# A change to a kernel

A Trainium2 kernel in raw Bass. Each change is traced through the code before it is run; then its result is given, and at the end why.

## The inputs

From the reference program:

~~~python
kernel_name = 'mk_flamingo_gated_d2_seqx_r4_ec4d10'
~~~

The reference program's inputs, by name, type and shape:

~~~text
x: float32 [4, 1024, 256]
ctx_1024: float32 [4, 77, 256]
mask_BxSxS2_bk0: bool [4, 1024, 77]
mask_1x1xSxS2_bk0: bool [1, 1, 1024, 77]
g_xattn: float32 [2]
g_ffn: float32 [2]
L0_xattn_Wq: float32 [256, 256]
L0_xattn_Wk: float32 [256, 256]
L0_xattn_Wv: float32 [256, 256]
L0_ffn_A: float32 [6, 100, 16]
L0_ffn_B: float32 [6, 16, 256]
L0_ffn_w_gate: float32 [256, 6]
L0_ffn_wt_w: float32 [256, 256]
L0_ffn_wt_b: float32 [256]
L0_ffn_wd_w: float32 [256, 256]
L0_ffn_wd_b: float32 [256]
L0_ffn_scale: float32 [1]
L1_xattn_Wv: float32 [16, 16]
L1_xattn_Wk: float32 [16, 16]
L1_xattn_Wq: float32 [16, 16]
L1_xattn_Wo: float32 [256, 256]
L1_xattn_bo: float32 [256]
L1_ffn_g_info: float32 [12, 2, 256]
L1_ffn_W_qkv: float32 [256, 768]
L1_ffn_W_proj: float32 [256, 256]
L1_ffn_b_proj: float32 [256]
~~~

## The kernel

This version passes the check below. Parts that the changes do not touch are left out, as marked.

~~~python
from contextlib import ExitStack
import numpy as np
import concourse.bass as bass
from concourse import mybir
F32 = mybir.dt.float32
BF16 = mybir.dt.bfloat16
U8 = mybir.dt.uint8
ALU = mybir.AluOpType
ACT = mybir.ActivationFunctionType
AX = mybir.AxisListType.X
B, S, C = 4, 1024, 256
KX = 77
H, D = 16, 16
E, L, R = 6, 100, 16
REG = 5
P = 128
T = B * S
NT = T // P
NC = T // 512
TB = S // P
# ... lines 21 to 27 left out
def build_program(nc, ins, out):
    ctx = ExitStack()
    with ctx:
# ... lines 31 to 34 left out
        X = sb("X", [P, NT, C])
# ... lines 36 to 39 left out
        XNT = R1[:, :].rearrange("p (j t) -> p j t", j=2)
        XN = sb("XN", [P, 2, 4, C])
        stats = sb("stats", [P, NT, 6])
        mv = sb("mv", [P, NT, 2])
        rstd = sb("rstd", [P, NT])
        mhalf = sb("mhalf", [P, NT])
        identF = sb("identF", [P, P])
# ... lines 47 to 49 left out
        ps = ctx.enter_context(nc.psum_tensor("ps", [P, 4096], F32))
        def bank(i, n=1):
            return ps[:, 512 * i:512 * (i + n)]
# ... lines 53 to 70 left out
        ballg, wtT, wdT = wa(0, 204, 2), wa(204, 512, 2), wa(716, 512, 2)
        ballT, wg = ballg[:, :, 0:96], ballg[:, :, 96:102]
        AT, A1x = wa(1228, 100), wa(1328, 98)
        BW = sb("BW", [P, C])
        BWt = sb("BWt", [P, 2, 97])
        wo1 = sb("wo1", [P, 2, C])
        wproj = sb("wproj", [P, 2, C])
        bo1 = sb("bo1", [P, C])
        bp2 = sb("bp2", [P, C])
# ... lines 80 to 90 left out
        s_ks = sem("setup_product")
        s_ksc = sem("setup_copied")
        s_st = sem("stats_done")
        s_ag = sem("aggregated")
# ... lines 95 to 97 left out
        s_xt = sem("chunk_transpose_copied")
# ... lines 99 to 115 left out
        s_e0 = sem("probs0")
# ... lines 117 to 119 left out
        s_x1 = sem("x1_added")
        NB16 = E * R
        OH96 = R3f[:, 0:1568].bitcast(BF16).rearrange("p (i n) -> p i n", i=NT)
        attn = R3f[:, 1568:4768].rearrange("p (i l) -> p i l", i=NT)
        OHT = R4[0:98, 0:2048].bitcast(BF16)
        ysel = R2f[0:NB16, 0:4096]
        yg = R2f[0:NB16 + E, 0:4096]
# ... lines 127 to 132 left out
        eq6 = small[:, 64:256].rearrange("p (i e) -> p i e", e=E)
# ... lines 134 to 139 left out
        s_wf = sem("ffn0_weights_loaded")
        s_fc = sem("ffn0_constants")
        s_xg = sem("gated_ln_added")
        s_gl = sem("gate_logits")
# ... lines 144 to 146 left out
        s_y = sem("y_product")
        s_yc = sem("y_copied")
# ... lines 149 to 165 left out
        XP = nc.dram_tensor("x_parts", (3, C, T), BF16).ap()
        KXP = nc.dram_tensor("ctx_key_parts", (3, C, B * KX), BF16).ap()
# ... lines 168 to 186 left out
        On = R1[:, :].rearrange("p (i c) -> p i c", i=NT)
# ... lines 188 to 239 left out
        QP = nc.dram_tensor("q_parts", (3, B * C, S), BF16).ap()
        KP = nc.dram_tensor("k_parts", (3, B * C, S), BF16).ap()
# ... lines 242 to 247 left out
        V2 = R3[:, :].rearrange("p (u k n) -> p u k n", u=UNITS, k=TB)
# ... lines 249 to 256 left out
        VST = [R5[:, 1024 * n:1024 * n + 1024].rearrange("p (k j d) -> p k j d", k=TB, j=4) for n in range(2)]
# ... lines 258 to 272 left out
        PnT = W[:, 1024:2048].rearrange("p (k n) -> p k n", k=TB)
# ... lines 274 to 404 left out
        USERS = [("score", n) for n in range(4 * SHIFT)]
# ... lines 406 to 424 left out
        def _(sp):
            def load_x(b):
                sp.dma_start(X[:, TB * b:TB * b + TB, :],
# ... lines 428 to 438 left out
            sp.dma_start(wg, ins["w_gate"].rearrange("(j p) n -> p j n", p=P)).then_inc(s_wf, 16)
            sp.dma_start(ballT, ins["ballT"].rearrange("(j p) n -> p j n", p=P)).then_inc(s_wf, 16)
            sp.dma_start(wtT, ins["wtT"].rearrange("(j p) n -> p j n", p=P)).then_inc(s_wf, 16)
            sp.dma_start(wdT, ins["wdT"].rearrange("(j p) n -> p j n", p=P)).then_inc(s_wf, 16)
            sp.dma_start(AT[0:NB16, :], ins["AT"]).then_inc(s_wf, 16)
            sp.wait_ge(s_fc, 2)
            sp.dma_start(A1x[1:L, 0:NB16], ins["A1"][1:L, :]).then_inc(s_wf, 16)
            sp.dma_start(BWt[:, :, 96], ins["wt_b"].rearrange("(j p) -> p j", p=P),
                         allow_slow_non_contiguous=True).then_inc(s_wf, 16)
            sp.dma_start(BW[97:98, :], ins["wd_b"].rearrange("(a n) -> a n", a=1)).then_inc(s_wf, 16)
            sp.dma_start(fscale, ins["scale"].rearrange("(a n) -> a n", a=1).to_broadcast([P, 1])).then_inc(s_wf, 16)
            sp.dma_start(wo1[:, :, :], ins["wo1T"].rearrange("(j p) n -> p j n", p=P)).then_inc(s_w1, 16)
            sp.dma_start(wproj[:, :, :], ins["wproj"].rearrange("(j p) n -> p j n", p=P)).then_inc(s_w1, 16)
            sp.dma_start(bo1[:, :], ins["bo1"].rearrange("(a n) -> a n", a=1).to_broadcast([P, C])).then_inc(s_w1, 16)
            sp.dma_start(bp2[:, :], ins["bproj"].rearrange("(a n) -> a n", a=1).to_broadcast([P, C])).then_inc(s_w1, 16)
# ... lines 454 to 499 left out
            def write_qk(dst, c, filled, written):
                rows = slice(C * (c // 2), C * (c // 2) + C)
# ... lines 502 to 555 left out
            for k in (2, 0, 1, 3):
                for b in range(B):
                    row = TB * (B * k + b)
                    sp.dma_start(CR[k, b].rearrange("g (i n) -> i g n", n=P),
                                 clsT[row:row + TB].unsqueeze(1).to_broadcast([TB, 4, P])
# ... lines 561 to 609 left out
            def store_out(c):
                sp.wait_ge(s_x3, NC + c + 1)
                sp.dma_start(out[c // 2].rearrange("(i p) c -> p i c", p=P)[:, 4 * (c % 2):4 * (c % 2) + 4, :],
                             X[:, 4 * c:4 * c + 4, :]).then_inc(s_out, 16)
# ... lines 614 to 649 left out
        def _(pool):
            pool.memset(identF[:, :], 0.0).then_inc(s_const, 1)
# ... lines 652 to 655 left out
            pool.affine_select(out=identF[:, :], in_=identF[:, :], compare_op=ALU.not_equal, fill=1.0,
                               base=0, pattern=[[-1, P]], channel_multiplier=1).then_inc(s_const, 1)
            pool.wait_ge(s_const, 5)
            pool.tensor_copy(identB[:, :], identF[:, :]).then_inc(s_const, 1)
# ... lines 660 to 664 left out
            def ln_rstd(k, batches=range(B)):
                for b in batches:
                    v = slice(TB * b, TB * b + TB)
                    pool.wait_ge(s_ag, B * k + b + 1)
                    pool.tensor_scalar(rstd[:, v], mv[:, v, 1], LN_EPS, None, ALU.add).then_inc(s_rs, 1)
# ... lines 670 to 675 left out
            for e in range(E):
                pool.memset(wtie[:, e:e + 1], float(E - e)).then_inc(s_fc, 1)
            ln_rstd(1)
            pool.wait_ge(s_fc, 2 + E)
            pool.wait_ge(s_wf, 16 * 9)
            pool.tensor_scalar(AT[0:NB16, :], AT[0:NB16, :], C ** -0.5, None, ALU.mult).then_inc(s_fc, 1)
            pool.memset(tiny, TINY).then_inc(s_v1m, 1)
            pool.wait_ge(s_y, NC)
            pool.wait_ge(s_ks, 9)
# ... lines 685 to 737 left out
            for m in range(2 * UNITS):
# ... lines 739 to 745 left out
                if m in (20, 23, 26, 29):
                    b = (m - 20) // 3
                    pool.wait_ge(s_xn, NC * 2 + 2 * b + 2)
                    xs = X[:, TB * b:TB * b + TB, :]
                    pool.tensor_tensor(xs, xs, bo1[:, :].unsqueeze(1).to_broadcast([P, TB, C]), ALU.add).then_inc(s_xb, 1)
# ... lines 751 to 761 left out
            for b in range(B):
                pool.memset(regm[0:REG, TB * b:TB * b + 1], 1.0).then_inc(s_c2, 1)
# ... lines 764 to 783 left out
            pool.wait_ge(s_vf, NC)
            def stage_values(u, j):
                pool.tensor_copy(VST[j][:, :, :, 0:D].unsqueeze(1),
                                 V2[:, bass.ds(u, 1)].rearrange("p u k (j d) -> p u k j d", j=4)).then_inc(s_vst, 1)
            for j in range(2):
                stage_values(j, j)
            pool.wait_ge(s_vst, 2)
            pool.wait_ge(s_qp, 3 * NC)
            for j in range(2):
                pool.memset(KST[j][NEG_ROW:MAX_ROW + 1], 1.0).then_inc(s_one, 1)
                pool.wait_ge(s_one, j + 1)
            pool.wait_ge(s_gb, 2)
            pool.wait_ge(s_xn, 4 * NC)
            for b in range(B):
                xs = X[:, TB * b:TB * b + TB, :]
                pool.tensor_tensor(xs, xs, bp2[:, :].unsqueeze(1).to_broadcast([P, TB, C]), ALU.add).then_inc(s_xb, 1)
            def divide_out(k, half):
                pool.wait_ge(s_od2[half], 80 * (2 * k + 2))
                pool.wait_ge(s_dd2[half], 48 * (k + 1))
                o = OT2[:, k % 2, k // 2, 512 * half:512 * half + 512]
                pool.tensor_tensor(o, o, Den2[half], ALU.mult).then_inc(s_nd2, 1)
            for u in range(UNITS):
                if u >= 3 and u % 2 == 1:
                    for half in range(2):
                        divide_out((u - 3) // 2, half)
                if u + 2 < UNITS:
                    pool.wait_ge(s_pv2, 2 + 16 * (u + 1))
                    stage_values(u + 2, u % 2)
            for half in range(2):
                divide_out(UNITS // 2 - 1, half)
        @block.scalar
        def _(act):
            for n, (dst, i, rows, cols) in enumerate(
                    [(kT0[:, j, :], 4 + j, P, 308) for j in range(2)]
                    + [(KW0[:, j, :], 6 + j, P, 308) for j in range(2)]):
                act.wait_ge(s_ks, n + 1)
                act.copy(dst, bank(i)[0:rows, 0:cols]).then_inc(s_ksc, 1)
# ... lines 821 to 828 stand in the diff
                    then(c)
            def probs0(b):
                act.wait_ge(s_nb0, 3 * b + 3)
                act.activation(P0[:, b, :], bank(4 + 2 * (b % 2), 2)[0:KX, :], ACT.Exp, bias=nb0[:, b:b + 1],
                               scale=1.0 / 16, accum_out=den0[:, b:b + 1]).then_inc(s_e0, 1)
            def beside_copies(c):
                if c == 1:
                    act.wait_ge(s_g, 32)
                    act.activation(gates[:, :], graw, ACT.Tanh).then_inc(s_gt, 1)
                    act.preload_act_table_set("natural_log_exp_and_others")
# ... lines 839 to 855 stand in the diff
            act.wait_ge(s_k1, 2)
            act.copy(kpart[:, 0], bank(2, 2).rearrange("p (j n) -> p j n", j=2)[:, :, 0:308]).then_inc(s_k1c, 1)
            for c in range(NC):
                act.wait_ge(s_ot, c + 1)
                act.copy(OHT[:, 512 * c:512 * c + 512], bank(4 + c % 2)[0:98, :]).then_inc(s_otc, 1)
            for c in range(NC):
                act.wait_ge(s_am, c + 1)
                for i in range(4):
                    ex = act.activation(attn[:, 4 * c + i, :], bank(4 + c % 2)[:, L * i:L * i + L], ACT.Exp,
                                        bias=amx[:, 4 * c + i, :])
                ex.then_inc(s_ae, 1)
            for c in range(NC):
                act.wait_ge(s_at, c + 1)
                act.copy(aT[:, 512 * c:512 * c + 512], bank(6 + c % 2)[0:L, :]).then_inc(s_atc, 1)
            act.wait_ge(s_atc, NC)
            def exponential(c):
                act.wait_ge(s_dl, c + 1)
                if c >= 3:
                    act.wait_ge(s_x2, c - 2)
                act.activation(comb[:, c % 3], bank(2 * (c % 2), 2), ACT.Exp, scale=fscale).then_inc(s_de, 1)
            def zero_factor(c):
                act.wait_ge(s_de, c + 1)
                if c >= 2:
                    act.wait_ge(s_z2, c - 1)
                act.activation(zfix[c % 2], comb[:, c % 3], ACT.Relu, bias=tiny, scale=-(2.0 ** 127)).then_inc(s_z1, 1)
            def log(c):
                act.wait_ge(s_z2, c + 1)
                act.activation(comb[:, c % 3], comb[:, c % 3], ACT.Ln).then_inc(s_ln, 1)
            def part_h(n, src):
                c = n // 2
                act.wait_ge(s_tr, NC * 2 + half_place(n) + 1)
                if c in (2, 3):
                    act.wait_ge(s_dl, NC)
                elif c >= 4:
                    act.wait_ge(s_pw[c % 2], 16 * (c // 2))
                act.copy(parts_of(c)[:, 0, n % 2], src).then_inc(s_ph, 1)
            def part_m(n):
                act.wait_ge(s_pr, half_place(n) + 1)
                act.copy(parts_of(n // 2)[:, 1, n % 2], xres[:, n // 2 % 2, n % 2]).then_inc(s_pm, 1)
# ... lines 895 to 912 left out
            for j in range(2):
                act.copy(V1a[:, :, 8 * j:8 * j + 8, 0:D],
# ... lines 915 to 920 left out
            def stage_rows1(m):
# ... lines 922 to 924 left out
                act.copy(mrow1[:, m % 2], bank(2)[SR:SR1, :]).then_inc(s_mrs, 1)
            def copy_out1(m):
# ... lines 927 to 929 left out
                act.copy(Oe[:, m % 2], bank(7)).then_inc(s_oc, 1)
# ... lines 931 to 949 left out
            for c in range(NC):
# ... lines 951 to 953 left out
                act.copy(OnT[:, c % 2], bank(2 * (c % 2), 2).rearrange("p (j t) -> p j t", j=2)).then_inc(s_onc, 1)
            def transpose_copy(c):
                act.wait_ge(s_tr, NC * 4 + c + 1)
                act.copy(XNT3[:, :, 512 * c:512 * c + 512],
                         bank(4, 2).rearrange("p (j t) -> p j t", j=2)).then_inc(s_xt, 1)
            def copy_sums(c):
# ... lines 960 to 962 left out
                act.copy(sums, bank(0)).then_inc(s_smc, 1)
            transpose_copy(0)
            for c in range(NC):
# ... lines 966 to 971 left out
                act.copy(PB2[:, c % 2, 0], q).then_inc(s_qh, 1)
# ... lines 973 to 979 left out
                act.copy(PB2[:, c % 2, 1], resQ[:, c % 2]).then_inc(s_qm, 1)
            for c in range(NC):
# ... lines 982 to 986 left out
                act.copy(PB2[:, c % 2, 0], k_pair(c).rearrange("p (j t) -> p j t", j=2)).then_inc(s_kh, 1)
# ... lines 988 to 990 left out
                act.copy(PB2[:, c % 2, 1], resK).then_inc(s_km, 1)
# ... lines 992 to 995 left out
            for b in range(B):
# ... lines 997 to 1004 left out
                act.copy(PnT, bank(6, 2).rearrange("p (k n) -> p k n", k=TB)).then_inc(s_rpc, 1)
# ... lines 1006 to 1015 left out
            def copy_out2(u, half):
# ... lines 1017 to 1019 left out
                act.copy(Oe2[:, half, :], bank(7)).then_inc(s_oe2, 1)
# ... lines 1021 to 1037 left out
        def _(pe):
# ... lines 1039 to 1043 left out
            for j in range(2):
                for i in range(2):
                    mm = pe.matmul(bank(4 + j)[:, 0:308], wk0[:, i, P * j:P * j + P], ctxT[:, i, :],
                                   start=(i == 0), stop=(i == 1))
                mm.then_inc(s_ks, 1)
            pe.wait_ge(s_ksc, 2)
            for j in range(2):
                for i in range(2):
                    mm = pe.matmul(bank(6 + j)[:, 0:308], wq0[:, i, P * j:P * j + P], kT0[:, i, :],
                                   start=(i == 0), stop=(i == 1))
                mm.then_inc(s_ks, 1)
            for n in range(2):
                for b in (2 * n, 2 * n + 1):
                    for i in range(2):
                        mm = pe.matmul(bank(4 + n)[0:KX, C * (b % 2):C * (b % 2) + C],
                                       ctxT[:, i, KX * b:KX * b + KX], wv0[:, i, :],
                                       start=(i == 0 and b % 2 == 0), stop=(i == 1), skip_group_check=True)
                mm.then_inc(s_ks, 1)
            def ln_transposes(k, then=lambda c: None, chunks=range(NC)):
                pe.wait_ge(s_const, 8)
                for c in chunks:
                    pe.wait_ge(s_xn, NC * k + c + 1)
                    if NC * k + c >= 2:
                        pe.wait_ge(s_xt, NC * k + c - 1)
                    for j in range(2):
                        for i in range(4):
                            mm = pe.transpose(bank(2 * (c % 2) + j)[:, P * i:P * i + P],
                                              ln_chunk_buf(c)[:, i, P * j:P * j + P], identF[:, :])
                    mm.then_inc(s_tr, 1)
                    then(c)
            def scores0(b):
                pe.wait_ge(s_xt, 2 * b + 2)
                if b < 2:
                    pe.wait_ge(s_ksc, 6)
                else:
                    pe.wait_ge(s_e0, b - 1)
                for q in range(2):
                    for i in range(2):
                        mm = pe.matmul(bank(4 + 2 * (b % 2) + q)[0:KX, :], KW0[:, i, KX * b:KX * b + KX],
# ... lines 1083 to 1088 stand in the diff
                    pe.wait_ge(s_xt, 6)
                if b == 1:
                    scores0(2)
                    pe.wait_ge(s_x1, 4)
                    ln_transposes(0, chunks=range(6, NC))
# ... lines 1094 to 1143 stand in the diff
            pe.wait_ge(s_bd, 3)
            pe.wait_ge(s_xt, 2 * NC)
            for j in range(2):
                mm = pe.matmul(bank(j)[:, 0:308], bd[:, 1, :], ctxT[:, j, :], start=True, stop=True)
            mm.then_inc(s_k1, 1)
            pe.wait_ge(s_k1c, 1)
            for j in range(2):
                mm = pe.matmul(bank(2 + j)[:, 0:308], bd[:, 2, :], k1T[:, j, :], start=True, stop=True)
            mm.then_inc(s_k1, 1)
            pe.wait_ge(s_gc, 7)
            for c in range(NC):
                if c >= 2:
                    pe.wait_ge(s_otc, c - 1)
                for i in range(4):
                    mm = pe.matmul(bank(4 + c % 2)[0:98, P * i:P * i + P], OH96[:, 4 * c + i, :], identB[:, :],
                                   start=True, stop=True)
                mm.then_inc(s_ot, 1)
            pe.wait_ge(s_otc, NC)
            def token_products(c, i, first):
                t = 512 * c + P * i
                o = bank(2 * (c % 2) + i // 2)[:, C * (i % 2):C * (i % 2) + C]
                if first:
                    for j in range(2):
                        pe.matmul(o, XNT[:, j, t:t + P], wdT[:, j, :], start=(i % 2 == 0 and j == 0), stop=False,
                                  skip_group_check=True)
                    return
                mm = pe.matmul(o, usel[:, t:t + P], BW[0:98, :], start=(c >= 2 and i % 2 == 0), stop=(c < 2),
                               skip_group_check=True)
                if c >= 2:
                    for j in range(2):
                        mm = pe.matmul(o, XNT[:, j, t:t + P], wdT[:, j, :], start=False, stop=(j == 1),
                                       skip_group_check=True)
                return mm
            pe.wait_ge(s_fc, 3 + E)
            for c in range(NC):
                pe.wait_ge(s_ys, c + 1)
                if c >= 2:
                    pe.wait_ge(s_ae, c - 1)
                for i in range(4):
                    t = 512 * c + P * i
                    mm = pe.matmul(bank(4 + c % 2)[:, L * i:L * i + L], ysel[:, t:t + P], AT[0:NB16, :],
                                   start=(i == 0), stop=True, skip_group_check=True)
# ... lines 1186 to 1189 left out
            for c in range(NC):
# ... lines 1191 to 1193 left out
                for i in range(4):
                    mm = pe.transpose(bank(6 + c % 2)[0:L, P * i:P * i + P], attn[:, 4 * c + i, :], identF[:, :])
# ... lines 1196 to 1204 left out
            def transpose_half(n, dst):
                pe.wait_ge(s_xn, NC * 2 + n // 2 + 1)
                for i in range(4):
                    mm = pe.transpose(dst[:, P * i:P * i + P],
                                      ln_chunk_buf(n // 2)[:, i, P * (n % 2):P * (n % 2) + P], identF[:, :])
# ... lines 1210 to 1223 left out
            for j in range(2):
                for b in range(B):
                    mm = pe.matmul(bank(j)[0:KX, P * b:P * b + P], ctxT[:, j, KX * b:KX * b + KX], bd[:, 0, :],
                                   start=(b == 0), stop=True, skip_group_check=True)
# ... lines 1228 to 1240 left out
            def max_product1(u, qs):
                b, hg = u // 4, u % 4
                pe.wait_ge(s_xs[u % 3], 16 * STACK_DMAS * (u // 3 + 1))
                for q in qs:
# ... lines 1245 to 1248 left out
                    pe.matmul(o, mb1[:, P * q:P * q + P], I4, start=True, stop=False, skip_group_check=True)
                    for j in range(4):
                        mm = pe.matmul(o[:, KX * j:KX * j + KX], Xs[u % 3][0:SR, j, P * q:P * q + P],
                                       K1s[0:SR, 4 * hg + j, KX * b:KX * b + KX], start=False, stop=True,
                                       skip_group_check=True)
# ... lines 1254 to 1290 left out
            def out_transposes1(m):
# ... lines 1292 to 1294 left out
                for i in range(4):
                    mm = pe.transpose(bank(3)[:, P * i:P * i + P], Oe[:, m % 2, P * i:P * i + P], identF[:, :])
# ... lines 1297 to 1313 left out
            def transposes1(c):
                if c >= 2:
                    pe.wait_ge(s_onc, c - 1)
                for j in range(2):
                    for i in range(4):
                        mm = pe.transpose(bank(2 * (c % 2) + j)[:, P * i:P * i + P],
                                          On[:, 4 * c + i, P * j:P * j + P], identF[:, :])
# ... lines 1321 to 1325 left out
            for c in range(NC):
# ... lines 1327 to 1333 left out
                for i in range(4):
                    o = bank(4 + 2 * (c % 2) + i // 2)[:, C * (i % 2):C * (i % 2) + C]
                    for j in range(2):
                        mm = pe.matmul(o, OnT[:, c % 2, j, P * i:P * i + P], wo1[:, j, :],
                                       start=(i % 2 == 0 and j == 0), stop=(j == 1), skip_group_check=True)
                mm.then_inc(s_wo, 1)
            def transposes3(c):
# ... lines 1341 to 1343 left out
                else:
                    pe.wait_ge(s_xt, NC * 2 + c)
                for j in range(2):
                    for i in range(4):
                        mm = pe.transpose(bank(4 + j)[:, P * i:P * i + P],
                                          ln_chunk_buf(c)[:, i, P * j:P * j + P], identF[:, :])
# ... lines 1350 to 1361 left out
            def sim_transposes(c):
# ... lines 1363 to 1365 left out
                for i in range(4):
                    mm = pe.transpose(bank(1)[:, P * i:P * i + P], sums[:, P * i:P * i + P], identF[:, :])
                mm.then_inc(s_smt, 1)
            def projection(o, kind, c):
                for j in range(2):
                    for i in range(2):
                        mm = pe.matmul(o[:, 512 * j:512 * j + 512],
                                       wqkv[:, i, C * kind + P * j:C * kind + P * j + P],
                                       XNT3[:, i, 512 * c:512 * c + 512], start=(i == 0), stop=(i == 1))
                mm.then_inc(s_qp, 1)
            def value_projection(c):
                for i in range(4):
                    for j in range(2):
                        mm = pe.matmul(bank(6 + i // 2)[:, C * (i % 2):C * (i % 2) + C],
                                       XNT3[:, j, 512 * c + P * i:512 * c + P * i + P], wqkv[:, j, 2 * C:3 * C],
                                       start=(i % 2 == 0 and j == 0), stop=(j == 1), skip_group_check=True)
# ... lines 1382 to 1393 left out
            def register_transposes(b):
# ... lines 1395 to 1399 left out
                for k in range(TB):
                    mm = pe.transpose(bank(6 + k // 4)[:, P * (k % 4):P * (k % 4) + P], Pn[:, P * k:P * k + P],
                                      identF[:, :])
                mm.then_inc(s_rpt, 1)
            def register_values(b):
                pe.wait_ge(s_rpc, b + 1)
                for k in range(TB):
                    for j in range(2):
                        mm = pe.matmul(bank(6)[64 * j:64 * j + 64, 0:P], PnT[:, k, 64 * j:64 * j + 64],
                                       V2[:, 4 * b + 2 * j:4 * b + 2 * j + 2, k, :],
                                       start=(k == 0), stop=(k == TB - 1))
# ... lines 1411 to 1420 left out
            for c in range(NC):
                if c + 1 < NC:
                    transposes3(c + 1)
                pe.wait_ge(s_xt, NC * 2 + c + 1)
# ... lines 1425 to 1433 left out
            for c in range(NC):
                if c >= 2:
                    pe.wait_ge(s_krs, c - 1)
                else:
                    pe.wait_ge(s_xt, NC * 3)
# ... lines 1439 to 1454 left out
                if c == 3:
                    pe.wait_ge(s_sc2, 9)
                    pe.transpose(bank(0)[0:2, 0:P], mm2, identF[:, :]).then_inc(s_cp, 1)
# ... lines 1458 to 1460 left out
                if c == 5:
                    pe.wait_ge(s_sc2, CLS_DONE - 1)
                    pe.transpose(bank(0)[:, 0:P], cls.rearrange("p k i -> p (k i)"), identF[:, :]).then_inc(s_cp, 1)
# ... lines 1464 to 1468 left out
            def take_third(what, n):
                place = PLACE[what, n]
                if place >= 3:
                    before, i = USERS[place - 3]
                    pe.wait_ge(s_sfree if before == "score" else s_bfree, i + 1)
# ... lines 1474 to 1482 left out
            def max_rows(o, half):
                pe.transpose(o[0:16, 0:P], MX[:, half].rearrange("p j q -> p (j q)"), identF[:, :]).then_inc(s_turn, 1)
            def values2(u, s, j):
# ... lines 1486 to 1489 left out
                for h in range(4):
                    mm = pe.matmul(bank(7)[32 * h:32 * h + 32, :], VST[j][:, k, h, :], PR[:, s % 2, h, :],
                                   start=(k == 0), stop=(k == TB - 1))
# ... lines 1493 to 1540 left out
            def project2(i):
# ... lines 1542 to 1552 left out
                o = bank(2 * (c % 2) + q // 2)[:, C * (q % 2):C * (q % 2) + C]
                for j in range(2):
                    mm = pe.matmul(o, OT2[:, j, c // 2, 512 * (c % 2) + P * q:512 * (c % 2) + P * q + P],
                                   wproj[:, j, :], start=(q % 2 == 0 and j == 0), stop=(j == 1),
                                   skip_group_check=True)
                if q == 3:
                    mm.then_inc(s_wo, 1)
            pe.sem_inc(s_pv2, 2)
            n = 0
            for what, arg in PROLOGUE:
                if what == "register scores":
                    register_scores(arg)
                elif what == "register transposes":
                    register_transposes(arg)
                elif what == "register values":
                    register_values(arg)
                elif what == "register sum":
                    register_sum(arg)
                else:
                    if n == 0:
                        pe.wait_ge(s_krs, NC)
                        pe.wait_ge(s_mst[0], 16 * MSTACK_DMAS)
                    if what == "tile":
                        max_tile(n, arg, 0)
                    else:
                        o = take_pair(n)
                        pe.wait_ge(s_tfree, 16)
                        max_rows(o, arg)
                    n += 1
            pe.wait_ge(s_one, 2)
            pe.wait_ge(s_stk[0], 16 * STACK2_DMAS)
            pe.wait_ge(s_row[0], 16)
            pe.wait_ge(s_rgn, B)
            for i in range(4 * SHIFT):
                scores2(0, i // 4, i % 4, 0)
                if i < LEAD:
                    max_tile(n + i, 32 - LEAD + i, 0)
            pe.wait_ge(s_vst, 1)
            for s in range(SHIFT - 1):
                values2(0, s, 0)
            for u in range(UNITS):
                body_pe(u, u % 2, (u + 1) // 2 + 1, last=u + 1 == UNITS)
            for i in range(14, NT):
# ... lines 1596 to 1612 stand in the diff
                    if NC * k + c >= 2:
                        before = (0, NC, 2 * NC, 4 * NC)[k]
                        halves = 4 if c in (2, 3) else 2 * (c - 1)
                        dve.wait_ge(s_tr, before + (halves if k == 2 and c >= 2 else c - 1))
                    if k == 1 and c >= 2:
                        dve.wait_ge(s_xg, c - 1)
                    for i in range(4):
                        ins_ = dve.tensor_scalar(ln_chunk_buf(c)[:, i, :], X[:, 4 * c + i, :],
                                                 mv[:, 4 * c + i, 0:1], rstd[:, 4 * c + i:4 * c + i + 1],
                                                 ALU.subtract, ALU.mult)
                    ins_.then_inc(s_xn, 1)
                    then(c)
            def stats0(b):
                dve.wait_ge(s_x[b], 16)
                for i in range(TB * b, TB * b + TB):
                    dve.bn_stats(stats[:, i, :], X[:, i, :]).then_inc(s_st, 1)
                for i in range(TB * b, TB * b + TB):
                    dve.wait_ge(s_st, i + 1)
                    ins_ = dve.bn_aggr(mv[:, i, :], stats[:, i, :])
                ins_.then_inc(s_ag, 1)
            def maximum0(b):
                sc = bank(4 + 2 * (b % 2), 2)[0:KX, :]
                dve.wait_ge(s_s0, b + 1)
                dve.copy_predicated(sc, M0[:, b, :], masked.to_broadcast([KX, S])).then_inc(s_nb0, 1)
                dve.wait_ge(s_nb0, 3 * b + 1)
                dve.tensor_reduce(mx0[:, b:b + 1], sc, AX, ALU.max).then_inc(s_nb0, 1)
                dve.wait_ge(s_nb0, 3 * b + 2)
                dve.tensor_scalar(nb0[:, b:b + 1], mx0[:, b:b + 1], -1.0 / 16, None, ALU.mult).then_inc(s_nb0, 1)
            def scale_values0(b):
                dve.wait_ge(s_e0, b + 1)
                dve.reciprocal(rd0[:, b:b + 1], den0[:, b:b + 1]).then_inc(s_rd0, 1)
                dve.wait_ge(s_rd0, b + 1)
                dve.tensor_scalar(V0s[:, b, :], V0[:, b, :], rd0[:, b:b + 1], gates[0:KX, 0:1],
                                  ALU.mult, ALU.mult).then_inc(s_v0, 1)
            stats0(0)
            stats0(1)
            ln_chunks(0, range(2), lambda c: None)
            stats0(2)
            stats0(3)
            ln_chunks(0, range(2, 4), lambda c: None)
            dve.wait_ge(s_const, 8)
            dve.wait_ge(s_m0, 64)
            dve.wait_ge(s_gt, 1)
            maximum0(0)
            ln_chunks(0, range(4, 6), lambda c: None)
# ... lines 1658 to 1681 stand in the diff
                                  w16[:, i, :].unsqueeze(1).to_broadcast([P, 8, 16]),
                                  blk[:, :].unsqueeze(2).to_broadcast([P, 8, 16]), ALU.mult).then_inc(s_bd, 1)
            G = bank(7)[:, 0:E * NT].rearrange("p (i e) -> p i e", e=E)
            dve.wait_ge(s_fc, 2 + E)
            dve.wait_ge(s_gl, NC)
            dve.tensor_reduce(gmx, G, AX, ALU.max).then_inc(s_gc, 1)
            dve.wait_ge(s_gc, 1)
            dve.tensor_tensor(eq6, G, gmx.unsqueeze(2).to_broadcast([P, NT, E]), ALU.is_equal).then_inc(s_gc, 1)
            dve.wait_ge(s_gc, 2)
            dve.tensor_tensor(eq6, eq6, wtie.unsqueeze(1).to_broadcast([P, NT, E]), ALU.mult).then_inc(s_gc, 1)
            dve.wait_ge(s_gc, 3)
            dve.tensor_reduce(gm2, eq6, AX, ALU.max).then_inc(s_gc, 1)
            dve.wait_ge(s_gc, 4)
            dve.tensor_tensor(eq6, eq6, gm2.unsqueeze(2).to_broadcast([P, NT, E]), ALU.is_equal).then_inc(s_gc, 1)
            dve.wait_ge(s_gc, 5)
            dve.tensor_copy(OH96[:, :, 0:NB16].rearrange("p i (e r) -> p i e r", e=E),
                            eq6.unsqueeze(3).to_broadcast([P, NT, E, R])).then_inc(s_gc, 1)
            dve.memset(OH96[:, :, NB16:98], 1.0).then_inc(s_gc, 1)
            for c in range(NC):
                dve.wait_ge(s_otc, c + 1)
                v = slice(512 * c, 512 * c + 512)
                dve.tensor_tensor(ysel[:, v], ysel[:, v], OHT[0:NB16, v], ALU.mult).then_inc(s_ys, 1)
            dve.wait_ge(s_k1c, 2)
            dve.tensor_tensor(kr1, bank(2, 2).rearrange("p (j n) -> p j n", j=2)[:, :, 0:308], kpart[:, 0],
                              ALU.subtract).then_inc(s_kr, 1)
            dve.wait_ge(s_kr, 1)
            dve.tensor_copy(kpart[:, 1], kr1).then_inc(s_kr, 1)
            dve.wait_ge(s_kr, 2)
            dve.tensor_tensor(kr1, kr1, kpart[:, 1], ALU.subtract).then_inc(s_kr, 1)
            dve.wait_ge(s_kr, 3)
            dve.tensor_copy(kpart[:, 2], kr1).then_inc(s_kr, 2)
            def attn_sum(c):
                v = slice(4 * c, 4 * c + 4)
                dve.wait_ge(s_ae, c + 1)
                dve.tensor_reduce(asum[:, v, :], attn[:, v, :], AX, ALU.add).then_inc(s_as, 1)
                dve.wait_ge(s_as, c + 1)
                dve.reciprocal(arec[:, v, :], asum[:, v, :]).then_inc(s_ar, 1)
# ... lines 1719 to 1733 left out
            def add_log(c):
                xs = X[:, 4 * c:4 * c + 4, :].rearrange("p i n -> p (i n)")
                dve.wait_ge(s_ln, c + 1)
                dve.scalar_tensor_tensor(xs, comb[:, c % 3], gates[:, 2:3], xs, ALU.mult, ALU.add).then_inc(s_x2, 1)
            def stats2(b):
                dve.wait_ge(s_x2, 2 * b + 2)
                for i in range(TB * b, TB * b + TB):
                    dve.bn_stats(stats[:, i, :], X[:, i, :]).then_inc(s_st, 1)
                for i in range(TB * b, TB * b + TB):
                    dve.wait_ge(s_st, NT * 2 + i + 1)
                    ins_ = dve.bn_aggr(mv[:, i, :], stats[:, i, :])
                ins_.then_inc(s_ag, 1)
# ... lines 1746 to 1760 left out
            ln_chunks(2, [0, 1], lambda c: None)
# ... lines 1762 to 1771 left out
            ln_chunks(2, [2], lambda c: None)
            add_zero_factor(7)
            add_log(6)
            ln_chunks(2, [3], lambda c: None)
# ... lines 1776 to 1790 left out
            def normalise1(m):
# ... lines 1792 to 1799 left out
                dst = On[:, TB * b + 4 * q:TB * b + 4 * q + 4, 64 * hg:64 * hg + 64]
# ... lines 1801 to 1807 left out
            for m in range(2 * UNITS):
# ... lines 1809 to 1811 left out
                if m in CHUNKS:
                    ln_chunks(2, [CHUNKS[m]], lambda c: None)
# ... lines 1814 to 1829 left out
            def x3_batch(b):
                for c in (2 * b, 2 * b + 1):
                    dve.wait_ge(s_wo, c + 1)
                    dve.wait_ge(s_xb, b + 1)
                    xs = X[:, 4 * c:4 * c + 4, :]
# ... lines 1835 to 1837 left out
            def stats3(tiles):
                for i in tiles:
                    dve.bn_stats(stats[:, i, :], X[:, i, :]).then_inc(s_st, 1)
            def aggregate3(b):
                for i in range(TB * b, TB * b + TB):
                    dve.wait_ge(s_st, NT * 3 + i + 1)
                    ins_ = dve.bn_aggr(mv[:, i, :], stats[:, i, :])
                ins_.then_inc(s_ag, 1)
            for b in range(B):
                x3_batch(b)
                if b + 1 < B:
                    stats3(range(TB * b, TB * b + TB))
# ... lines 1850 to 1856 left out
                if b == 2:
                    ln_chunks(3, range(2), lambda c: None)
# ... lines 1859 to 1864 left out
            for c in range(NC):
                if c + 2 < NC:
                    ln_chunks(3, [c + 2], lambda c: None)
# ... lines 1868 to 1877 left out
                if c < 2:
                    stats3(range(NT - TB + 4 * c, NT - TB + 4 * c + 4))
# ... lines 1880 to 1884 left out
            def link(ins_, wait=True):
                ch[0] += 1
                ins_.then_inc(s_sc2, 1)
                if wait:
                    dve.wait_ge(s_sc2, ch[0])
            def class_chain(c):
# ... lines 1891 to 1906 left out
                if c == 3:
                    dve.wait_ge(s_cp, 1)
                    link(dve.tensor_reduce(mmr, bank(0)[0:2, 0:P], AX, ALU.max))
                    link(dve.tensor_scalar(mmd, identF[0:2, 0:2], mmr, None, ALU.mult))
# ... lines 1911 to 2026 left out
            def x4_chunk(c):
                dve.wait_ge(s_wo, NC + c + 1)
                dve.wait_ge(s_xb, B + c // 2 + 1)
                xs = X[:, 4 * c:4 * c + 4, :]
# ... lines 2031 to 2048 left out
def kernel(**inputs):
# ... lines 2050 to 2054 left out
    lay = {
        "x": i["x"],
        "ctxT": i["ctx_1024"].transpose(2, 0, 1).reshape(C, B * KX),
# ... lines 2058 to 2065 left out
        "ballT": i["L0_ffn_B"].transpose(2, 0, 1).reshape(C, E * R),
        "AT": i["L0_ffn_A"].transpose(0, 2, 1).reshape(E * R, L),
        "A1": i["L0_ffn_A"].transpose(1, 0, 2).reshape(L, E * R),
        "wtT": i["L0_ffn_wt_w"].T,
        "wt_b": i["L0_ffn_wt_b"],
        "wdT": i["L0_ffn_wd_w"].T,
# ... lines 2072 to 2089 left out
    out = nc.dram_tensor("out_0", (B, S, C), F32, kind="ExternalOutput").ap()
# ... lines 2091 to 2093 left out
~~~

## The check

Each version is built for the chip and then run in the instruction-level simulator with its race detector on. The run must end, and the outputs must be finite and agree with the reference within bounds. A version can fail by a data race, a semaphore race, a deadlock, NaN or inf, wrong values, a read of memory that it has not written, or a refusal by the build. The simulator fills memory that was never written with NaN and refuses most reads of bytes that still belong to an earlier tile.

## Change 1, to the kernel above

~~~diff
--- before.py
+++ after.py
@@ -821,8 +821,8 @@
             for n in range(2):
                 act.wait_ge(s_ks, 5 + n)
                 act.copy(V0[:, 2 * n:2 * n + 2, :], bank(4 + n)[0:KX, :].rearrange("p (b n) -> p b n", b=2)).then_inc(s_ksc, 1)
-            def ln_copy(k, then=lambda c: None):
-                for c in range(NC):
+            def ln_copy(k, then=lambda c: None, chunks=range(NC)):
+                for c in chunks:
                     act.wait_ge(s_tr, NC * k + c + 1)
                     act.copy(XNT[:, :, 512 * c:512 * c + 512],
                              bank(2 * (c % 2), 2).rearrange("p (j t) -> p j t", j=2)).then_inc(s_xt, 1)
@@ -839,17 +839,20 @@
                 if c in (3, 5):
                     probs0((c - 3) // 2)
             ln_copy(0, beside_copies)
-            for b in range(2, B):
-                probs0(b)
-            for j in range(2):
-                act.wait_ge(s_ks, 6 + j + 1)
-                act.copy(BWt[:, j, 0:NB16], bank(4 + j)[:, 0:NB16]).then_inc(s_ksc, 1)
-            act.wait_ge(s_ks, 6 + 3)
-            act.copy(BW[0:97, :], bank(6)[0:97, 0:C]).then_inc(s_ksc, 1)
             def y_copy(c):
                 act.wait_ge(s_y, c + 1)
                 act.copy(yg[:, 512 * c:512 * c + 512], bank(5 + c % 2)[0:NB16 + E, :]).then_inc(s_yc, 1)
-            ln_copy(1, lambda c: y_copy(c - 1) if c >= 1 else None)
+            probs0(2)
+            ln_copy(1, chunks=range(2))
+            probs0(3)
+            y_copy(0)
+            for j in range(2):
+                act.wait_ge(s_ks, 6 + j + 1)
+                act.copy(BWt[:, j, 0:NB16], bank(4)[:, NB16 * j:NB16 * j + NB16]).then_inc(s_ksc, 1)
+            act.wait_ge(s_ks, 6 + 3)
+            act.copy(BW[0:97, :], bank(4)[0:97, C:2 * C]).then_inc(s_ksc, 1)
+            y_copy(1)
+            ln_copy(1, lambda c: y_copy(c - 1) if c >= 3 else None, range(2, NC))
             y_copy(NC - 1)
             act.wait_ge(s_k1, 1)
             act.copy(k1T, bank(0, 2).rearrange("p (j n) -> p j n", j=2)[:, :, 0:308]).then_inc(s_k1c, 1)
@@ -1083,6 +1086,34 @@
                                        XNT[:, i, S * b + 512 * q:S * b + 512 * q + 512],
                                        start=(i == 0), stop=(i == 1))
                 mm.then_inc(s_s0, 1)
+            def y_and_gates(c):
+                pe.wait_ge(s_xt, NC + c + 1)
+                if c >= 2:
+                    pe.wait_ge(s_yc, c - 1)
+                else:
+                    pe.wait_ge(s_wf, 16 * 9)
+                    pe.wait_ge(s_e0, 3 + c)
+                for j in range(2):
+                    mm = pe.matmul(bank(5 + c % 2)[0:NB16 + E, :], ballg[:, j, :], XNT[:, j, 512 * c:512 * c + 512],
+                                   start=(j == 0), stop=(j == 1))
+                mm.then_inc(s_y, 1)
+            def gates_back(c):
+                pe.wait_ge(s_yc, c + 1)
+                for i in range(4 * c, 4 * c + 4):
+                    mm = pe.matmul(bank(7)[:, E * i:E * i + E], yg[:, P * i:P * i + P],
+                                   identF[0:NB16 + E, NB16:NB16 + E], start=(i == 0), stop=True,
+                                   skip_group_check=True)
+                mm.then_inc(s_gl, 1)
+            def expert_products():
+                for j in range(2):
+                    for i in range(2):
+                        mm = pe.matmul(bank(4)[:, NB16 * j:NB16 * j + NB16], wtT[:, i, P * j:P * j + P], ballT[:, i, :],
+                                       start=(j == 0 and i == 0), stop=(i == 1), skip_group_check=True)
+                    mm.then_inc(s_ks, 1)
+                pe.wait_ge(s_ksc, 8)
+                for j in range(2):
+                    mm = pe.matmul(bank(4)[0:97, C:2 * C], BWt[:, j, :], wdT[:, j, :], start=(j == 0), stop=(j == 1))
+                mm.then_inc(s_ks, 1)
             ln_transposes(0, lambda c: scores0(c // 2) if c in (1, 3) else None, range(6))
             for b in range(B):
                 if b == 0:
@@ -1094,50 +1125,34 @@
                     pe.wait_ge(s_xt, NC)
                 if b == 2:
                     scores0(3)
+                    ln_transposes(1, chunks=range(2))
+                if b == 3:
+                    y_and_gates(0)
+                    expert_products()
                 pe.wait_ge(s_v0, b + 1)
                 for g in range(4):
                     n = 4 * b + g
                     if n >= 4:
                         pe.wait_ge(s_x1, n - 3)
+                    if b == 2:
+                        pe.wait_ge(s_xt, NC + 1 + g // 2)
                     for i in range(2):
                         q = P * (2 * g + i)
                         mm = pe.matmul(bank(g)[:, C * i:C * i + C], P0[:, b, q:q + P], V0s[:, b, :],
                                        start=(i == 0), stop=True, skip_group_check=True)
                     mm.then_inc(s_o0, 1)
-            pe.wait_ge(s_wf, 16 * 9)
-            pe.wait_ge(s_e0, B)
-            for j in range(2):
-                for i in range(2):
-                    mm = pe.matmul(bank(4 + j)[:, 0:NB16], wtT[:, i, P * j:P * j + P], ballT[:, i, :],
-                                   start=(i == 0), stop=(i == 1))
-                mm.then_inc(s_ks, 1)
-            pe.wait_ge(s_ksc, 8)
-            for j in range(2):
-                mm = pe.matmul(bank(6)[0:97, 0:C], BWt[:, j, :], wdT[:, j, :], start=(j == 0), stop=(j == 1))
-            mm.then_inc(s_ks, 1)
-            pe.wait_ge(s_x1, 4 * B)
-            pe.wait_ge(s_ksc, 9)
-            def y_and_gates(c):
-                pe.wait_ge(s_xt, NC + c + 1)
-                if c >= 2:
-                    pe.wait_ge(s_yc, c - 1)
-                for j in range(2):
-                    mm = pe.matmul(bank(5 + c % 2)[0:NB16 + E, :], ballg[:, j, :], XNT[:, j, 512 * c:512 * c + 512],
-                                   start=(j == 0), stop=(j == 1))
-                mm.then_inc(s_y, 1)
-            def gates_back(c):
-                pe.wait_ge(s_yc, c + 1)
-                for i in range(4 * c, 4 * c + 4):
-                    mm = pe.matmul(bank(7)[:, E * i:E * i + E], yg[:, P * i:P * i + P],
-                                   identF[0:NB16 + E, NB16:NB16 + E], start=(i == 0), stop=True,
-                                   skip_group_check=True)
-                mm.then_inc(s_gl, 1)
             def with_y(c):
                 if c >= 1:
                     y_and_gates(c - 1)
                 if c >= 2:
                     gates_back(c - 2)
-            ln_transposes(1, with_y)
+            y_and_gates(1)
+            pe.wait_ge(s_e0, B)
+            gates_back(0)
+            pe.wait_ge(s_x1, 4 * B - 2)
+            ln_transposes(1, chunks=[2])
+            pe.wait_ge(s_x1, 4 * B)
+            ln_transposes(1, with_y, range(3, NC))
             y_and_gates(NC - 1)
             gates_back(NC - 2)
             gates_back(NC - 1)
@@ -1596,17 +1611,6 @@
                 project2(i)
         @block.vector
         def _(dve):
-            def ln_stats(k, before):
-                for b in range(B):
-                    before(b)
-                    for i in range(TB * b, TB * b + TB):
-                        dve.bn_stats(stats[:, i, :], X[:, i, :]).then_inc(s_st, 1)
-                    for i in range(TB * b, TB * b + TB):
-                        dve.wait_ge(s_st, NT * k + i + 1)
-                        ins_ = dve.bn_aggr(mv[:, i, :], stats[:, i, :])
-                    ins_.then_inc(s_ag, 1)
-                    if k >= 1 and b == 2:
-                        ln_chunks(k, range(2), lambda c: None)
             def ln_chunks(k, chunks, then):
                 for c in chunks:
                     dve.wait_ge(s_rs, 2 * (B * k + c // 2) + 2)
@@ -1658,24 +1662,48 @@
             maximum0(1)
             scale_values0(0)
             ln_chunks(0, range(6, NC), lambda c: None)
-            def xattn0_batch(b):
-                if 1 <= b < B - 1:
-                    maximum0(b + 1)
+            def add_values0(b):
                 for g in range(4):
                     dve.wait_ge(s_o0, 4 * b + g + 1)
                     xs = X[:, TB * b + 2 * g:TB * b + 2 * g + 2, :]
                     dve.tensor_tensor(xs, bank(g).rearrange("p (i c) -> p i c", i=2), xs, ALU.add).then_inc(s_x1, 1)
-                if b + 1 < B:
-                    scale_values0(b + 1)
                 dve.wait_ge(s_x1, 4 * b + 4)
+            def stats1(b):
+                for i in range(TB * b, TB * b + TB):
+                    dve.bn_stats(stats[:, i, :], X[:, i, :]).then_inc(s_st, 1)
+                for i in range(TB * b, TB * b + TB):
+                    dve.wait_ge(s_st, NT + i + 1)
+                    ins_ = dve.bn_aggr(mv[:, i, :], stats[:, i, :])
+                ins_.then_inc(s_ag, 1)
             def gated_ln(c):
                 dve.wait_ge(s_xn, NC + c + 1)
                 xs = X[:, 4 * c:4 * c + 4, :]
                 dve.scalar_tensor_tensor(xs, ln_chunk_buf(c), gates[:, 2:3], xs, ALU.mult, ALU.add).then_inc(s_xg, 1)
-            ln_stats(1, xattn0_batch)
-            for c in range(2):
-                gated_ln(c)
-            ln_chunks(1, range(2, NC), gated_ln)
+            add_values0(0)
+            scale_values0(1)
+            stats1(0)
+            maximum0(2)
+            add_values0(1)
+            scale_values0(2)
+            ln_chunks(1, range(2), lambda c: None)
+            maximum0(3)
+            stats1(1)
+            add_values0(2)
+            scale_values0(3)
+            stats1(2)
+            gated_ln(0)
+            ln_chunks(1, [2], lambda c: None)
+            add_values0(3)
+            gated_ln(1)
+            ln_chunks(1, [3], lambda c: None)
+            gated_ln(2)
+            ln_chunks(1, [4], lambda c: None)
+            stats1(3)
+            for c in range(5, NC):
+                gated_ln(c - 2)
+                ln_chunks(1, [c], lambda c: None)
+            gated_ln(NC - 2)
+            gated_ln(NC - 1)
             dve.wait_ge(s_w1, 16 * 28)
             for i in range(3):
                 dve.tensor_tensor(bd[:, i, :].rearrange("p (g d) -> p g d", g=8),
~~~

### Trace

1. Hunks in order.
- ACT `ln_copy` gains `chunks`.
- ACT order becomes `probs0(2)`, LN1 copies 0-1, `probs0(3)`, `y_copy(0)`, two BWt copies (bank 4, columns 0:96 and 96:192), BW copy (bank 4, columns 256:512), `y_copy(1)`, then LN1 copies 2-7 with `y_copy(c-1)`.
- PE gains early `y_and_gates`, `gates_back` and `expert_products`. Expert products move from banks 4, 5, 6 to bank 4 alone.
- The PE batch loop gains LN1 transposes 0-1 at b=2, `y_and_gates(0)` and `expert_products()` at b=3, and a wait on `s_xt`.
- The old PE product block goes, with its waits `s_wf`, `s_e0` B, `s_x1` 16 and `s_ksc` 9.
- DVE loses `ln_stats` and gets a hand-ordered schedule of `add_values0`, `stats1`, `ln_chunks` and `gated_ln`.

2. LN1 transposes 0-1 on PE. They write banks 0-3, which held the batch 1 products. Could DVE still be reading them? They wait `s_xn` 9 and 10. DVE issues `ln_chunks(1, range(2))` after `add_values0(1)`, which ends on `dve.wait_ge(s_x1, 8)`. Closed. Batch 2 products into banks 0,1 wait `s_xt` 9, and those into banks 2,3 wait 10, beside `s_x1` 5 to 8. Both old readers are covered.

3. XNT reuse. LN1 copy 0 overwrites XNT columns 0:512 after `s_tr` 9. All four `scores0` calls precede that transpose on PE. The Trainium skill's tensor engine page says matmuls start and complete in program order, so `s_tr` 9 implies the score reads are finished.

4. XN buffers. LN1 chunk 0 waits `s_tr` 7 (chunk 6 out of buffer 0), and chunk 1 waits 8. Chunk 2 waits `s_tr` 9 and `s_xg` 1; `gated_ln(0)` stands before it. Chunk 4 waits `s_tr` 11 and `s_xg` 3, chunk 7 waits 14 and 6. Each `gated_ln(c-2)` precedes its chunk, and gates 6 and 7 finish the row, so `s_xg` reaches 8.

5. Statistics. `stats1(0)` to `stats1(3)` keep `s_st` order, with aggregation waits from 33 to 64. Chunks 0-1 need `s_rs` 10, chunks 2-3 need 12, chunks 4-5 need 14, chunks 6-7 need 16. `stats1(1)` precedes chunk 2, `stats1(2)` precedes chunk 4, and `stats1(3)` precedes chunk 6. Pool supplies each in batch order.

6. Is there a circular wait? ACT `probs0(2)` needs `s_nb0` 9, from `maximum0(2)`, which needs `s_s0` 3. PE issues `scores0(2)` before the batch 1 products, so that clears. `scale_values0(2)` needs `s_e0` 3, available. `maximum0(3)` needs `scores0(3)`, issued at b=2 before the LN1 transposes. ACT then copies LN1 0-1 and does `probs0(3)`. PE's `y_and_gates(0)` needs `s_e0` 3 and `s_xt` 9. `pe.wait_ge(s_ksc, 8)` needs the two BWt copies, which follow `y_copy(0)` on `s_y` 1. Batch 3 then meets `s_v0` 4. `add_values0(3)` follows, then chunk 3 and chunk 4; chunk 4's `s_tr` 11 needs PE's chunk 2 transpose, whose needs are `s_xn` 11, `s_x1` 14 and `s_yc` 1. The loop does not close on itself.

7. Y banks. `y_and_gates(0)` uses bank 5 after `s_e0` 3, so batch 2 scores have been read. `y_and_gates(1)` uses bank 6 after `s_e0` 4. Calls 2 and 3 wait `s_yc` 1 and 2. `gates_back(0)` takes bank 7 after `s_e0` 4; only i=0 starts, so later columns find cleared bits and overwrite. Calls with c=3..7 produce y 2 to 6 and gates 1 to 5, and the tail finishes 7 and 6, 7. ACT's `y_copy` indices run 0 to 7 once each.

8. Yg bytes are `R2f`; `y_copy(0)` now precedes the last attention products. The placement of P0 and V0 lies in omitted lines, so nothing is concluded there.

9. Chunk 2 transposes reuse banks 0,1 after `s_x1` 14 (batch 3, g=0,1), and chunk 3 reuses banks 2,3 after 16. The removed `s_ksc` 9 wait is replaced by order: BW's copy precedes `y_copy(1)` on ACT's FIFO, and `y_and_gates(3)` waits `s_yc` 2 before any later use of BW or bank 4.

10. Expert products, flags. j=0,i=0 has start=True and clears all of bank 4. j=1,i=0 has start=False and finds columns 96:192 clear, so it overwrites; i=1 adds. Values are right.

11. Expert products, ordering. The loop does `mm.then_inc(s_ks, 1)` inside j: after columns 0:96 `s_ks` becomes 7, and PE continues with j=1 into `bank(4)[:, 96:192]` with no wait. ACT does `act.wait_ge(s_ks, 6 + j + 1)`, 7 for j=0, then `act.copy(BWt[:, 0, 0:96], bank(4)[:, 0:96])`. Does anything order this read against the two j=1 matmuls? The next PE wait, `s_ksc` 8, stands after them. ACT's earlier `y_copy(0)` waits only `s_y` 1, raised before `expert_products`. Nothing orders them. Formerly j=0 was bank 4 and j=1 bank 5, so the same early increment was harmless.

12. The bytes are disjoint, but the Trainium skill's PSUM page says a TensorE write and a ScalarE read in one bank and quadrant collide even at disjoint columns, and that guarding must be by bank. Both cover all four quadrants. `y_copy(0)` of 512 columns may delay ACT past the matmuls, but that is timing, not an edge.

13. The later BW product is safe: `s_ksc` 8 covers both copies, and `s_ks` 9 comes after its last matmul.

14. Semaphore waits, cycle test and values close. The remaining fault is the unordered bank 4 pair of step 11. The forecast is a PSUM bank conflict reported as a race; the doubt is whether the detector works by bank or only by bytes and by actual overlap.

Verdict before the run: it fails with a data race (chance of passing: 40 in 100).

### Result

The version failed with a data race.

~~~text
PsumBankConflict: PSUM bank conflict (core 0): Activation READ(ps) and the earlier PE WRITE(ps) both use PSUM bank 4, partitions 0-31, and nothing orders them: the earlier instruction is PE instruction #142 and engine Activation is only synchronized with PE instructions through #140.
Prior Instruction I-5448 :  PE Matmult out=[dt.float32@ps_set+2144:[[4096, 128], [1, 96]]] in=[dt.float32@W_set+2254:[[4608, 128], [1, 96]], dt.float32@W_set+2740:[[4608, 128], [1, 128]]] start_tensor_calc=False stop_tensor_calc=True tile_size=(128, 128) tile_position=(0, 0)  update:S[setup_product]++1
Current Instruction I-1962 : ACT TensorCopy wait:S[setup_product]>=7 out=[dt.float32@BWt_set:[[194, 128], [1, 96]]] in=[dt.float32@ps_set+2048:[[4096, 128], [1, 96]]]  update:S[setup_copied]++1
~~~

## Trying a fix

Step 11 found this: PE #140 raises `setup_product` to 7, I-1962 waits only for that, and I-5448 (#142, `j=1`, `i=1`) writes columns 96:192 of bank 4 unordered. Both copies must wait for 8, the increment #142 itself carries; the packed bank can stay.

~~~diff
--- before.py
+++ after.py
@@ -848,5 +848,5 @@
             y_copy(0)
             for j in range(2):
-                act.wait_ge(s_ks, 6 + j + 1)
+                act.wait_ge(s_ks, 6 + 2)
                 act.copy(BWt[:, j, 0:NB16], bank(4)[:, NB16 * j:NB16 * j + NB16]).then_inc(s_ksc, 1)
             act.wait_ge(s_ks, 6 + 3)
~~~

At 8 all four matmuls of the pair have finished, so neither copy meets a write. PE issues them without waiting between, so 8 is reachable; the increment to 9 stands behind `s_ksc` 8, after both copies. No count changes. The main risk is a fault hidden so far: `y_copy(0)` and `y_copy(1)` now write `yg` before batch 3 finishes, and the placement of `P0` and `V0s` is left out. Chance of passing: 80 in 100.

The patched version passed the check.

The run confirms that waiting for 8 orders both writes before either read; the patched version was not run on a chip. The patch cures the fault and gives up only the first copy's overlap with the `j=1` products. `mm.then_inc(s_ks, 2)` after the `j` loop, in place of the increment inside it, should also serve; it was not run. The forecast is wrong to count `y_copy(1)` as a risk to `P0` and `V0s`: its `s_y` 2 comes from `y_and_gates(1)`, which PE issues after the batch 3 products that read them. Only `y_copy(0)` writes `yg` before those products.

## Why change 1 failed

The deciding rule is in the message: a TensorE write and a ScalarE read both use one PSUM bank and the same partitions, and nothing orders them, though the columns are disjoint; the Trainium skill's PSUM page adds that the two in one bank and quadrant at once collide even at disjoint columns, with error 1004 and mostly wrong read data. Separate banks protected the early increment before the change. A chip would be harmed whenever the two overlap in time; no chip run is shown.

The trace in hindsight. The forecast before the first run was right, by the right cause: step 11 decided it, with step 12 supplying the bank rule. Step 13 holds: `s_ksc` 8 covers both copies. The doubt in step 14, whether the detector works by bank or only by bytes and actual overlap, is settled for the bytes: it names the bank though the columns are disjoint. Step 8 rested on left-out lines and concluded nothing; the patched version passes with the early `y_copy(0)` and the one-bank layout kept.

To carry over. When products that had separate PSUM banks are packed into one, check every write by one engine against every read by another in the same bank and quadrant, disjoint columns included. Either the read must wait for the write, as both copies now do for the `j=1` products, or the write must wait for the read, as the BW product does through `s_ksc` 8.
